# Conditioned subspace rotation followed by a modulated attention and MLP block

A Trainium2 kernel in raw Bass, and a series of changes to it. Each change is traced through the code, then its result is given.

The kernel holds 2048 tokens of width 288 in `X` as 16 tiles of 128 rows. It builds a 64-column basis and the exponential of a skew matrix by repeated squaring, and adds the rotation term that `delta` computes to `X` tile by tile. The tokens are then normalised, turned in chunks of 512 columns and modulated, projected by F16 high and low halves, and attended in 32 units with subtracted row maxima, before a gated projection and a GELU MLP. Each engine runs its own program inside `nc.Block`, and named semaphores order every hand-over. The eight PSUM banks and the large buffers `big`, `stage` and `scratch` are reused by several phases through overlapping views.

## The inputs

The reference program's inputs, by name, type and shape:

~~~text
x: float32 [2, 1024, 288]
cond_1152: float32 [2, 288]
L0_cond_P: float32 [288, 64]
L0_cond_W: float32 [2016, 288]
L0_cond_b: float32 [2016]
L1_cond_qkv_w: float32 [288, 864]
L1_cond_qkv_b: float32 [864]
L1_cond_proj_w: float32 [288, 288]
L1_cond_proj_b: float32 [288]
L1_cond_fc1_w: float32 [288, 1152]
L1_cond_fc1_b: float32 [1152]
L1_cond_fc2_w: float32 [1152, 288]
L1_cond_fc2_b: float32 [288]
L1_cond_ada_w: float32 [288, 1728]
L1_cond_ada_b: float32 [1728]
~~~

## The kernel

This version passes the check below. Parts that the changes do not touch are left out, as marked.

~~~python
from contextlib import ExitStack
import concourse.bass as bass
from concourse import mybir
F32 = mybir.dt.float32
F16 = mybir.dt.float16
ALU = mybir.AluOpType
ACT = mybir.ActivationFunctionType
AX = mybir.AxisListType
B, T, D = 2, 1024, 288
R = 64
H, DH = 16, 18
MLP = 4 * D
P = 128
NT = B * T // P
CH = 512
NCH = B * T // CH
TPC = CH // P
BLK = ((0, 128), (128, 128), (256, 32))
NF = MLP // P
NSKEW = R * (R - 1) // 2
WTILES = 16
WROWS = NSKEW // WTILES
SQUARINGS = 16
FINE = 64.0
EPS = 1e-6
def build(nc, x, c, pmat, wskew, bskew, qkv_w, qkv_b, proj_w, proj_b, fc1_w, fc1_b, fc2_w, fc2_b, ada_w, ada_b, out):
    with ExitStack() as ctx:
        def sb(name, shape, dt=F32):
            return ctx.enter_context(nc.sbuf_tensor(name, shape, dt))
        def sem(name):
            return ctx.enter_context(nc.semaphore(name))
        psum = ctx.enter_context(nc.psum_tensor("psum", [P, 8, 512], F32))
        bank = [psum[:, i, :] for i in range(8)]
        X = sb("X", [P, NT, D])
        big = sb("big", [P, 22528])
        WL = big[0:WROWS, 0:WTILES * D].rearrange("p (t n) -> p t n", t=WTILES)
        o = WTILES * D
        ZT = big[:, 0:T]
        ROT = big[:, T:T + D].bitcast(F16).rearrange("p (s n) -> p s n", s=2)
        ZS = big[:, 5472:5472 + T].bitcast(F16).rearrange("p (s n) -> p s n", s=2)
        AD = big[:, T + D:T + 3 * D].rearrange("p (g n) -> p g n", g=2)
        ADA = big[:, o:o + 18 * D].rearrange("p (b n) -> p b n", b=3)
        o += 18 * D
        SW1 = big[:, o:o + 12 * D].rearrange("p (b n) -> p b n", b=3)
        o += 12 * D
        assert 8192 + 2048 <= o - 3 * D and 12288 + 2 * D <= o
        SWP = big[:, o:o + 3 * D].rearrange("p (b n) -> p b n", b=3)
        o += 3 * D
        WPG = big[:, WTILES * D:(WTILES + 3) * D].rearrange("p (b n) -> p b n", b=3)
        GATE0 = big[:, 12288:12288 + B * D].rearrange("p (b n) -> p b n", b=B)
        JUNK = big[0:WROWS, o:o + 4 * D].rearrange("p (a n) -> p a n", a=4)
        o += 6 * D
        assert o <= 22528 - 3 * B * T
        XT = big[:, 22528 - 3 * B * T:22528].rearrange("p (b t) -> p b t", b=3)
        stage = sb("stage", [P, 18 * D])
        SWQ = stage[:, 0:9 * D].rearrange("p (b n) -> p b n", b=3)
        SW2 = stage[:, 9 * D:18 * D].rearrange("p (b n) -> p b n", b=NF)
        WQ = sb("WQ", [P, 5, 3 * D], F16)
        WP = sb("WP", [P, B, 5, D], F16)
        W1 = sb("W1", [P, 5, MLP], F16)
        W2 = sb("W2", [P, 2, NF, D], F16)
        GATE = sb("GATE", [P, B, D])
        MOD = sb("MOD", [P, 4, 3, B])
# ... lines 64 to 67 left out
        used = [0]
        def part(rows, *dims):
            n = 1
            for d in dims:
                n *= d
            a = scratch[0:rows, used[0]:used[0] + n]
            used[0] += n
            if len(dims) == 2:
                a = a.rearrange("p (a b) -> p a b", a=dims[0])
            if len(dims) == 3:
                a = a.rearrange("p (a b c) -> p a b c", a=dims[0], b=dims[1])
            return a
        VR = part(WROWS, 2, B, WTILES)
        BR = part(WROWS, WTILES)
        ADAB = part(1, 6 * D)
# ... lines 83 to 85 left out
        TWO = part(R, R)
        II = part(P, P)
        PS = part(P, 3, R)
        PT2 = part(P, D)
        CT = part(P, 3, B)
        SC = part(P, 3, 3, B)
        GA = part(P, 2 * R + 2)
        RI = part(P, R + 2)
        SG = part(P, R)
        RHO = part(R, R)
        ROWS = part(P, 4, R + 1)
        CO = part(P, R + 2)
        DJ = part(R, R)
        dg = part(R, 8)
        V2 = part(P, R)
        UP = part(R, B, R)
        NEGI = part(P, R)
        XX = part(P, 2 * R)
        YY = part(P, 2, 2 * R)
# ... lines 105 to 108 left out
        GATEB = scratch[0:1, o:o + 2 * D].rearrange("p (g n) -> p g n", g=2)
        SC32 = scratch[:, o + 2 * D:o + 2 * D + 96].rearrange("p (b n) -> p b n", b=3)
        ST = sb("ST", [P, 2, 8, NT])
        MV = sb("MV", [P, 2, NT, 2])
        BN = sb("BN", [P, 2, 6])
        SELV = sb("SELV", [P, DH], F16)
        ident16 = sb("ident16", [P, P], F16)
        MX = sb("MX", [P, NCH, 64])
        MRT = sb("MRT", [64, NCH, P], F16)
        RD = sb("RD", [P, 2, 2, 16])
        o = 0
        DX = D + 64
        XN = scratch[:, o:o + 2 * TPC * DX].rearrange("p (a t n) -> p a t n", a=2, t=TPC)
        o += 2 * TPC * DX
        T32 = scratch[:, o:o + 2 * CH].rearrange("p (a n) -> p a n", a=2)
        VG = scratch[:, 0:4 * CH].rearrange("p (a c g d) -> p a c g d", a=2, c=2, g=16)
        o += 2 * CH
        OT = [scratch[:, o + a_ * 5 * CH // 2:o + a_ * 5 * CH // 2 + CH] for a_ in range(2)]
        HT = scratch[:, o:o + 5 * CH].bitcast(F16).rearrange("p (a s n) -> p a s n", a=2, s=5)
        o += 5 * CH
        HV = scratch[:, o:o + 8 * D].bitcast(F16).rearrange("p (a h s d) -> p a h s d", a=8, h=H, s=2)
        assert o + 8 * D <= 4 * 2112 + 2 * D
        HQ = stage[:, 0:4096].bitcast(F16).rearrange("p (a w h c) -> p a w h c", a=TPC, w=2, h=H)
        TOK = scratch[:, 9312:9320]
        QKT = [big[:, 14336:22528].bitcast(F16).rearrange("p (w c) -> p w c", w=2),
               big[:, 0:8192].bitcast(F16).rearrange("p (w c) -> p w c", w=2)]
        VT = big[:, 8192:12288].bitcast(F16)
        E = big[:, 12288:12288 + 4 * CH].rearrange("p (a c n) -> p a c n", a=2, c=2)
        AO = stage[:, 0:NT * D].rearrange("p (b a e c d) -> p b a e c d", b=B, a=8, e=2, c=8)
        GT = [big[:, 0:NF * CH].bitcast(F16).rearrange("p (s f n) -> p s f n", s=2, f=NF),
              big[:, NF * CH:2 * NF * CH].bitcast(F16).rearrange("p (s f n) -> p s f n", s=2, f=NF)]
        G32 = big[:, 2 * NF * CH:2 * NF * CH + 2 * CH].rearrange("p (a n) -> p a n", a=2)
        YT = big[:, 2 * (NF + 1) * CH:2 * (NF + 1) * CH + 6 * D].rearrange("p (a n) -> p a n", a=6)
        B2ALL = stage[:, NT * D:NT * D + D]
        GB2 = scratch[:, 8704:8704 + B * D].rearrange("p (b n) -> p b n", b=B)
        vd = nc.dram_tensor("skew_entries", [B, NSKEW], F32, kind="Internal").ap()
# ... lines 145 to 159 left out
        rho_ready, row_ready = sem("rho_ready"), sem("row_ready")
        a_row, a_sign, two_ready = sem("a_row"), sem("a_sign"), sem("two_ready")
        fill_ready, fill_done = sem("fill_ready"), sem("fill_done")
        skew_psum, skew_ready = sem("skew_psum"), sem("skew_ready")
        exp_psum, exp_sb = sem("exp_psum"), sem("exp_sb")
        diag, root, basis = sem("diag"), sem("root"), sem("basis")
        rot_psum, rot_sb, z_split = sem("rot_psum"), sem("rot_sb"), sem("z_split")
        delta_ready, x_rot = sem("delta_ready"), sem("x_rot")
        weights = sem("weights")
        folded = sem("folded")
        mod_part = sem("mod_part")
        bn_s, stats, root2, scales = sem("bn_s"), sem("stats"), sem("root2"), sem("scales")
        ht_ones = sem("ht_ones")
        xn_ready, tr_ready, t32_ready, cast_done, split_done = (
            sem(n) for n in ("xn_ready", "tr_ready", "t32_ready", "cast_done", "split_done"))
        qk_ready, qk_high, qk_low = sem("qk_ready"), sem("qk_high"), sem("qk_low")
        att_const = sem("att_const")
        col_ready, col_done = sem("col_ready"), sem("col_done")
        vcol_ready, vcol_done = sem("vcol_ready"), sem("vcol_done")
        mr_psum, mr_ready = sem("mr_psum"), sem("mr_ready")
        max_in = [sem(f"max_in{i}") for i in range(NCH)]
        mx_ready, mx_used = sem("mx_ready"), sem("mx_used")
        s_ready, exp_done = sem("s_ready"), sem("exp_done")
        vg_psum, vg_ready, pv_ready, o_sum, o_norm = (sem(n) for n in ("vg_psum", "vg_ready", "pv_ready", "o_sum", "o_norm"))
# ... lines 184 to 189 left out
        PIV = [bank[0], bank[1]]
        SPREAD = [bank[2], bank[5]]
        FILL = [bank[3], bank[4]]
        EXPM = bank[6]
        MISC = bank[7]
        TWOP, BELOW, IIP, ROTP = MISC[R:P, 0:R], MISC[:, 2 * R:3 * R + 2], bank[2][:, 0:2 * R], bank[5]
        UPPER, LOWER = slice(0, R), slice(R, P)
        XB = [bank[2], bank[3], bank[7], bank[4]]
        BRP = SPREAD[1][0:WROWS, D:D + WTILES]
        work = ["P'", (0, 0), (0, 1), (0, 2), (2, 0), (2, 1), (2, 2), (1, 0), (1, 1), (1, 2), (3, 0), (3, 1), (3, 2),
                "ada 0", "ada 1", (0, 3), (1, 3), "mod"]
        A_STEP = {"P'": 3, "ada 0": 1, "mod": 2, "ada 1": 1}
        ZT_AT = 34
        ADA_ROWS = ((0, 1, 3, 4), (2, 5))
        FG = len(work) - 1
        NFILL = FG + 5
        XDONE = [work.index((i + 2, 2)) + 1 for i in range(2)]
# ... lines 207 to 210 left out
        ROWS_AT = 4
        PRELUDE, KEEP, SHORT, THIN = 2, 320, 192, 96
        LAG = 2
        EXP_AT = 44
# ... lines 215 to 224 left out
        def skew_now(k):
            n = B * (k - 7) if k < 12 else 5 + k - 7
            return range(n, min(n + (2 if k < 12 else 1), B * WTILES)) if k >= 7 else range(0)
        V_END = 33
        NEXP = 3 + SQUARINGS
        LAST = max(piece_at[-1] + 3, EXP_AT + NEXP + 3, R + 1)
# ... lines 231 to 233 left out
        TURN_AT = ((5, 6, 7), (2, 4, 6), (2, 4, 6), ())
        DELTA_AT = ((4, 5, 6, 7), (1, 3, 5, 7))
        FC2_AT = (2, 4, 6, 8)
        def modulated(n):
            return n if n < NCH else n - NCH
        TRB = [bank[0], bank[1]]
        TR3 = [bank[0], bank[1], bank[4]]
        TR0 = [bank[0], bank[1], bank[7]]
        QB = [bank[7], bank[5], bank[6]]
        MXB, VB, PO = [bank[3], bank[4]], [bank[2], bank[7]], [bank[5], bank[6]]
        SB = [[bank[0], bank[1]], MXB]
        OB = VB
        FB = [bank[2], bank[3], bank[4]]
        YB = [bank[5], bank[6]]
        PARTS = ((0, 0, P), (1, 1, P), (2, 0, P), (3, 1, P), (0, 2, P), (1, 3, P), (4, 4, 98))
        TILES = (0, 2, 1, 3)
        NQ = 3 * TPC
        UB, CB = [bank[2], bank[5]], [bank[6], bank[7]]
        UNITS = 16 * B
        QSCALE = 8.0
        RANGE = 16.0
        MROW = 16.0
        MASK = (240.0, -60000.0)
        HALVES = 3 * DH
        MROWS = HALVES + 8
        jobs, slots = [], {}
        for pr in range(2 * NCH):
            for k in range(12 if pr < NCH else 8):
                slots.setdefault(6 * pr + 7 + k // 2, []).append(len(jobs))
                jobs.append((pr, k // 4, k % 4))
            for n in (0, 1):
                if pr == (4, 6)[n]:
                    slots.setdefault((36, 48)[n], []).append(len(jobs))
                    jobs.append(("max", n))
        JOB = {j: i for i, j in enumerate(jobs)}
        AHEAD = {24 + 3 * s_ // 2: s_ for s_ in range(16)}
        LATER = {st: 1 for st in range(16)}
        ROWS_LATER, ROWS_BANK = {8: 2, 16: 3}, {8: VB[0], 16: MXB[0]}
        PAIRED = 18
        DVE_AT = 17
        GATE_AT = 1
        EXP_TABLE_AT = 2 * NQ + 1
        NSLOT = 6 * 2 * NCH + 7 + 4
        assert max(slots) < NSLOT
        def unit(gu):
            n, i = divmod(gu, NQ)
            return n, i // 3, TILES[i // 3], i % 3
        def later(st):
            return [16 + sum(LATER.get(i, 0) for i in range(st)) + k for k in range(LATER.get(st, 0))]
        NORMS = [(0, TPC * n, TPC) for n in range(NCH)] + [(1, 0, TPC), (1, TPC, TPC), (1, 8, 8)]
        def operand(s_, c_, w, g, rows):
            b, u = divmod(s_, 16)
            return QKT[b][R * c_:R * c_ + rows, w, P * (4 * u + g):P * (4 * u + g + 1)]
        def columns(dst, first, q):
            return dst[:, P * first:P * (first + 16)].rearrange("p (v h m) -> p h v m", v=16, h=H)[:, 4 * q:4 * q + 4]
        block = ctx.enter_context(nc.Block())
        @block.sync
        def _(sp):
            for b, (r0, n) in enumerate(BLK):
                sp.dma_start(PS[0:n, b, :], pmat[r0:r0 + n, :]).then_inc(in_p, 16)
            sp.wait_ge(ct_clear, 1)
            for b, (r0, n) in enumerate(BLK):
                sp.dma_start(CT[0:n, b, :], c[:, r0:r0 + n].rearrange("b p -> p b"), allow_slow_non_contiguous=True).then_inc(in_c, 16)
            sp.dma_start(BR, bskew.rearrange("(p t) -> p t", p=WROWS)).then_inc(in_br, 16)
            sp.dma_start(WL, wskew.rearrange("(p t) n -> p t n", p=WROWS)).then_inc(in_w, 16)
# ... lines 299 to 301 left out
            def staged(w, bias, dst, s_):
                sp.dma_start(dst[:, 0:2, :], w[0:2 * P, :].rearrange("(b p) n -> p b n", p=P)).then_inc(s_, 16)
                for g in range(3):
                    sp.dma_start(dst[32 * g:32 * g + 32, 2, :], w[2 * P:D, :]).then_inc(s_, 16)
                for g in range(2):
                    sp.dma_start(dst[96 + g:97 + g, 2, :], bias.rearrange("(a n) -> a n", a=1)).then_inc(s_, 16)
# ... lines 308 to 326 left out
            def max_row(n):
                if n < 2:
                    sp.wait_ge(col_done, JOB[("max", n)] + 1)
                else:
                    sp.wait_ge(mr_ready, n - 1)
                for c_ in range(2):
                    at = 32 * P * (n % 2)
                    row = QKT[n // 2][R * c_ + MROWS:R * c_ + MROWS + 1, 0, at:at + 32 * P]
                    sp.dma_start(row.rearrange("p (u j) -> p u j", u=32), MRT[32 * c_:32 * c_ + 32, n, :]).then_inc(max_in[n], 16)
# ... lines 336 to 343 left out
        def _(pool):
            steps = [0]
            def chain(ins):
                steps[0] += 1
                ins.then_inc(pool_step, 1)
                pool.wait_ge(pool_step, steps[0])
# ... lines 350 to 381 left out
            for src, dst, n, s_ in ((SWQ, WQ, 3 * D, in_wq), (SW1, W1, MLP, in_w1)):
                pool.wait_ge(s_, 96)
                chain(pool.tensor_scalar(src[:, 0:2, :], src[:, 0:2, :], FINE, None, ALU.mult))
                chain(pool.tensor_copy(dst[:, 0:2, :], src[:, 0:2, :]))
                pool.tensor_tensor(dst[:, 2:4, :], src[:, 0:2, :], dst[:, 0:2, :], ALU.subtract).then_inc(weights, 1)
                r = slice(0, 98)
                chain(pool.tensor_scalar(src[r, 2, :], src[r, 2, :], FINE, None, ALU.mult))
                chain(pool.tensor_copy(dst[r, 4, :], src[r, 2, :]))
                chain(pool.tensor_scalar(dst[r, 4, :], dst[r, 4, :], lowrow[r, :], None, ALU.mult))
                pool.tensor_tensor(dst[r, 4, :], src[r, 2, :], dst[r, 4, :], ALU.add).then_inc(weights, 1)
            pool.wait_ge(in_w2, 16)
            chain(pool.tensor_scalar(SW2, SW2, FINE, None, ALU.mult))
            chain(pool.tensor_copy(W2[:, 0], SW2))
            pool.tensor_tensor(W2[:, 1], SW2, W2[:, 0], ALU.subtract).then_inc(weights, 1)
            chain(pool.tensor_copy(TOK, ident[:, 0:8]))
            for j in range(1, 16):
# ... lines 398 to 400 left out
                chain(pool.tensor_scalar(HQ[:, i, 0, :, HALVES:MROWS], hot, MASK[0], None, ALU.mult))
                chain(pool.tensor_scalar(HQ[:, i, 1, :, HALVES:MROWS], hot, -MASK[1], MASK[1], ALU.mult, ALU.add))
                chain(pool.memset(HQ[:, i, 0, :, MROWS:R], 0.0))
                chain(pool.memset(HQ[:, i, 1, :, MROWS:R], MROW))
            pool.tensor_copy(ident16[:, :], ident[:, :]).then_inc(att_const, 1)
            pool.wait_ge(att_const, 1)
            for i in range(2):
                cols = slice(CH * i, CH * i + CH)
                pool.wait_ge(fill_done, work.index((i, 3)) + 1)
                chain(pool.tensor_copy(ZS[:, 0, cols], ZT[:, cols]))
                pool.tensor_tensor(ZS[:, 1, cols], ZT[:, cols], ZS[:, 0, cols], ALU.subtract).then_inc(z_split, 1)
                pool.wait_ge(z_split, i + 1)
            pool.wait_ge(rot_psum, 3)
            for a_ in range(2):
                pool.memset(HT[96:P, a_, 4, :], FINE).then_inc(ht_ones, 1)
                pool.wait_ge(ht_ones, a_ + 1)
            pool.wait_ge(in_wp, 96)
            pool.wait_ge(fill_done, FG + 3)
            for b in range(B):
                r = slice(0, 98)
                chain(pool.tensor_tensor(WPG[:, 0:2, :], SWP[:, 0:2, :], GATE0[:, b, :].unsqueeze(1).broadcast_to([P, 2, D]), ALU.mult))
                chain(pool.tensor_copy(WP[:, b, 0:2, :], WPG[:, 0:2, :]))
                pool.tensor_tensor(WP[:, b, 2:4, :], WPG[:, 0:2, :], WP[:, b, 0:2, :], ALU.subtract).then_inc(folded, 1)
                chain(pool.tensor_tensor(WPG[r, 2, :], SWP[r, 2, :], GATE0[r, b, :], ALU.mult))
                chain(pool.tensor_copy(WP[r, b, 4, :], WPG[r, 2, :]))
# ... lines 426 to 428 left out
            pool.wait_ge(in_b2, 16)
            pool.wait_ge(fill_done, NFILL)
            for b in range(B):
                chain(pool.tensor_scalar(GB2[:, b, :], GATE[:, b, :], FINE * FINE, None, ALU.mult))
# ... lines 433 to 441 left out
        def _(pe):
            def clock(out, left, cols):
                pe.matmul(out[:, 0:cols], left, left[:, 0:1].broadcast_to([P, cols]), start=True, stop=True)
            pe.wait_ge(dense, 1)
# ... lines 446 to 499 left out
            def gate(n):
                f = MISC
                pe.wait_ge(fill_done, n)
                g, b = divmod(n - FG - 1, 2)
                row = 32 * g + b
                pe.matmul(f[:, 0:D], ident[0:R, row:row + 1].broadcast_to([R, P]), AD[0:R, 1, :], start=True, stop=True).then_inc(fill_ready, 1)
            def skew_matrix():
                pe.wait_ge(consts, 2)
                pe.wait_ge(up_in, 16 * (R // 2))
                pe.matmul(IIP, ident[:, :], II[:, :], start=True, stop=True)
                for b in range(B):
                    o_ = EXPM[R * b:R * b + R, 0:R]
                    pe.matmul(o_, ident[0:R, 0:R], UP[:, b, :], start=True, stop=False)
                    mm = pe.matmul(o_, UP[:, b, :], NEGI[UPPER, :], start=False, stop=True)
                mm.then_inc(skew_psum, 1)
# ... lines 515 to 571 left out
            def kept(t):
                if t == 1:
                    pe.wait_ge(fill_done, FG + 1)
                pe.matmul(XB[t][:, 0:D], ident[:, :], X[:, t, :], start=True, stop=False)
            for t in (0, 1, 3):
# ... lines 577 to 580 left out
            for b in range(B):
                g = slice(R * b, R * b + R)
                mm = pe.matmul(EXPM[g, 0:R], last[g, R:2 * R], V2[g, :], start=True, stop=True)
            mm.then_inc(rot_psum, 1)
            pe.wait_ge(a_sign, R)
            kept(2)
            pe.wait_ge(rot_sb, 1)
            for b in range(B):
                g = slice(R * b, R * b + R)
                mm = pe.matmul(ROTP[g, 0:R], T1[g, :], V2[g, :], start=True, stop=True)
            mm.then_inc(rot_psum, 1)
            clock(PIV[1], ident[:, :], 2 * P)
            pe.wait_ge(rot_sb, 2)
            for b in range(B):
                g = slice(R * b, R * b + R)
                mm = pe.matmul(PIV[0][g, 0:D], NTs[g, :], PT2[g, :], start=True, stop=True)
            mm.then_inc(rot_psum, 1)
            clock(PIV[1], ident[:, :], 2 * P)
            pe.wait_ge(rot_sb, 3)
            pe.wait_ge(z_split, 2)
            def delta(t, parts=slice(0, 3)):
                if t == TPC:
                    pe.wait_ge(bn_s, 2 * TPC)
                if t >= TPC:
                    pe.wait_ge(x_rot, max(t - 1, TPC))
                b, a = divmod(t, 8)
                g = slice(R * b, R * b + R)
                out = XB[t] if t < TPC else FILL[t % 2]
                for z, r in ((0, 0), (1, 0), (0, 1))[parts]:
                    if t == 0 and r:
                        pe.wait_ge(rot_sb, 4)
                    mm = pe.matmul(out[:, 0:D], ZS[g, z, P * a:P * a + P], ROT[g, r, :], start=t >= TPC and z + r == 0, stop=r == 1)
                    if r:
                        mm.then_inc(delta_ready, 1)
            def turn(n, blocks=(0, 1, 2)):
                attended = NCH <= n < 2 * NCH
                if attended:
                    pe.wait_ge(o_norm, 8 * ((n - NCH) // 2 + 1))
                for b in blocks:
                    r0, k = BLK[b]
                    idx = 3 * n + b
                    f = TR3[b] if attended else TR0[b] if n == 0 else TRB[idx % 2]
                    if NCH < n < 2 * NCH or idx in (6 * NCH, 6 * NCH + 1):
                        pe.wait_ge(split_done, idx - 2)
                    elif idx > 2 and n != NCH:
                        pe.wait_ge(cast_done, idx - 1)
                    for j in range(TPC):
                        cols = slice(P * j, P * j + P)
                        rows = 96 if b == 2 else P
                        if b == 0 and not attended:
                            pe.wait_ge(xn_main, TPC * modulated(n) + j + 1)
                        if b == 2 and not attended:
                            pe.wait_ge(xn_ready, modulated(n) + 1)
                        if n < NCH:
                            mm = pe.transpose(f[0:rows, cols], XN[:, n % 2, j, r0:r0 + rows], order[:, :])
                            continue
                        if not attended:
                            mm = pe.transpose(f[0:rows, cols], XN[:, n % 2, j, r0:r0 + rows], ident[:, :])
                            continue
                        at = D * (TPC * (n - NCH) + j) + r0
                        if b < 2:
                            mm = pe.transpose(f[:, cols], stage[:, at:at + P], ident[:, :])
                        else:
                            for g in range(3):
                                mm = pe.matmul(f[32 * g:32 * g + 32, cols], stage[:, at:at + 32], ident[:, :], start=True, stop=True)
                    mm.then_inc(tr_ready, 1)
            def maxima(s_):
                if s_ % 4 == 0:
                    pe.wait_ge(col_done, JOB[(s_ // 4, 1, 3)] + 1)
                if s_ == 0:
                    pe.wait_ge(x_rot, NT)
# ... lines 652 to 658 left out
            def max_turn(out, n):
                pe.wait_ge(mx_used, 8 * (n + 1))
                return pe.transpose(out[0:64, 0:P], MX[:, n, :], ident[:, :])
            def v_columns(out, pr, q):
                slot = 4 * (pr // 2 % 2) + 2 * (pr % 2)
                for hh in range(4):
                    for c_ in range(2):
                        mm = pe.matmul(out[R * c_:R * c_ + 2 * DH, P * hh:P * hh + P],
                                       HV[:, slot + c_, 4 * q + hh, :, :].rearrange("p s d -> p (s d)"), ident16[:, :],
                                       start=True, stop=True)
                return mm
            def job(i):
                if i == 0:
                    pe.wait_ge(att_const, 1)
                    pe.wait_ge(fill_done, NFILL)
                if i >= 2:
                    pe.wait_ge(col_done, i - 1)
                out = CB[i % 2]
                if jobs[i][0] == "max":
                    max_turn(out, jobs[i][1]).then_inc(col_ready, 1)
                    return
                pr, w, q = jobs[i]
                pe.wait_ge(qk_low, 6 * pr + 3 + w + 1)
                if w == 2:
                    mm = v_columns(out, pr, q)
                else:
                    for hh in range(4):
                        for c_ in range(2):
                            mm = pe.matmul(out[R * c_:R * c_ + R, P * hh:P * hh + P], HQ[:, 2 * (pr % 2) + c_, w, 4 * q + hh, :],
                                           ident16[:, :], start=True, stop=True)
                mm.then_inc(col_ready, 1)
            def qkv(gu):
                n, i, a, w = unit(gu)
# ... lines 692 to 698 left out
                for p_, (a_, w_, r) in enumerate(PARTS):
                    if gu % NQ == 0 and p_ == 6:
                        pe.wait_ge(split_done, 3 * n + 3)
                    mm = pe.matmul(UB[gu % 2][:, 0:D], HT[0:r, n % 2, a_, P * a:P * a + P], WQ[0:r, w_, D * w:D * w + D],
                                   start=(p_ == 0), stop=(p_ == 6))
                mm.then_inc(qk_ready, 1)
            for t, parts in ((0, slice(0, 2)), (1, slice(0, 2)), (0, slice(2, 3)), (1, slice(2, 3)), (2, slice(0, 3)), (3, slice(0, 3))):
                delta(t, parts)
            for _ in range(3):
                clock(PIV[1], ident[:, :], 2 * P)
            for t in range(TPC, TPC + 2):
                delta(t)
                clock(PIV[1], ident[:, :], 2 * P)
            turn(0)
# ... lines 713 to 741 left out
            def v_late(w, q):
                pe.wait_ge(vg_ready, w)
                if q >= 2:
                    pe.wait_ge(vcol_done, 4 * (w - 4) + q - 1)
                v_columns(VB[q % 2], w, q).then_inc(vcol_ready, 1)
# ... lines 747 to 861 left out
        def _(act):
            act.wait_ge(in_c, 48)
            act.activation(SC[:, 0], CT[:, :, :], ACT.Exp, scale=-1.0).then_inc(silu_e, 1)
            def fill_out(n):
# ... lines 866 to 874 left out
                elif work[n] == "mod":
                    act.wait_ge(consts, 2)
                    fv = f[:, 0:3 * P].rearrange("p (m v b) -> p v m b", m=3, v=4)[:, :, :, 0:B]
                    for q in range(2):
                        cp = act.activation(MOD[:, q:4:2, 0:2, :], fv[:, q:4:2, 0:2, :], ACT.Copy, scale=FINE, bias=FINE * q)
                        for rep in range(3):
                            cp = act.activation(MOD[32 * rep:32 * rep + 32, q:4:2, 2, :], fv[0:32, q:4:2, 2, :], ACT.Copy, scale=FINE, bias=FINE * q)
                            if rep < 2 or q == 0:
                                cp.then_inc(mod_part, 1)
                elif work[n][0] == "a":
                    g = int(work[n][-1])
                    rows = 32 * len(ADA_ROWS[g])
                    cp = act.copy(AD[0:rows, g, :], f[0:rows, 0:D])
                else:
                    i, b = work[n]
                    if b < 3:
                        k = BLK[b][1]
                        cp = act.copy(XT[0:k, b, CH * i:CH * i + CH], f[0:k, :])
                    else:
                        act.wait_ge(v_all, 1)
                        cp = act.mul(ZT[:, CH * i:CH * i + CH], f[:, :], 1.0 / RANGE)
                cp.then_inc(fill_done, 1)
            for k in range(LAST + 1):
                if k < R - 1:
                    act.wait_ge(piv_inv, k + 1)
                    act.activation(RHO[:, k:k + 1], RI[UPPER, k:k + 1], ACT.Sqrt, scale=1.0).then_inc(rho_ready, 1)
                    act.wait_ge(rho_ready, k + 1)
                    act.wait_ge(new, k + 3)
                    act.activation(ROWS[LOWER, k % 4, :], PIV[k % 2][UPPER, 0:R + 1], ACT.Copy, scale=RHO[:, k:k + 1]).then_inc(row_ready, 1)
                for n, i in last_piece.items():
                    if piece_at[i] == k - 1:
                        fill_out(n)
                if k == EXP_AT:
                    act.wait_ge(skew_psum, 1)
                    for h in range(2):
                        act.mul(XX[:, R * h:R * h + R], EXPM[:, 0:R], (1 - 2 * h) * 2.0 ** -SQUARINGS).then_inc(skew_ready, 1)
            act.wait_ge(diag, 1)
            act.activation(dg[:, 2:3], dg[:, 0:1], ACT.Sqrt, scale=1.0).then_inc(root, 1)
            act.wait_ge(root, 4)
            act.mul(V2[LOWER, :], GA[UPPER, R:2 * R], dg[:, 5:6]).then_inc(basis, 1)
            def norm_root(q):
                l, t0, k = NORMS[q]
                act.wait_ge(stats, q + 1)
                act.activation(ST[:, l, 1, t0:t0 + k], ST[:, l, 0, t0:t0 + k], ACT.Sqrt).then_inc(root2, 1)
            def turn_out(n, l, blocks=(0, 1, 2)):
                if 2 <= n < NCH:
                    act.wait_ge(qk_ready, NQ * (n - 1))
                elif n < NCH + 2 and l is None:
                    act.wait_ge(o_turned, 2 * (UNITS // 4))
                elif NCH < n < 2 * NCH + 2:
                    act.wait_ge(proj_ready, TPC * (n - NCH - 1))
                elif n >= 2 * NCH + 2:
                    act.wait_ge(fc1_ready, NF * (n - 2 * NCH - 1))
                for b in blocks:
                    idx = 3 * n + b
# ... lines 930 to 933 left out
                    if l is None:
                        act.mul(high, src, FINE).then_inc(cast_done, 1)
                        continue
                    if idx >= 2:
                        act.wait_ge(split_done, idx - 1)
                    full = T32[0:rows, idx % 2, :]
                    for dst, s_ in ((full, t32_ready), (high, cast_done)):
                        act.activation(dst, src, ACT.Identity, scale=MOD[0:rows, 2 * l + 1, b, batch:batch + 1],
                                       bias=MOD[0:rows, 2 * l, b, batch:batch + 1]).then_inc(s_, 1)
            def high(gu):
                n, i, a, w = unit(gu)
# ... lines 945 to 948 left out
                if w == 2:
                    if n >= 2:
                        act.wait_ge(col_ready, JOB[(2 * (n - 2) + i // 2, 2, 3)] + 1)
                    act.mul(HV[:, 4 * (n % 2) + i, :, 0, :], src, QSCALE / (FINE * FINE)).then_inc(qk_high, 1)
                    return
                if n:
                    act.wait_ge(col_ready, JOB[(2 * (n - 1) + i // 2, w, 3)] + 1)
                dst = HQ[:, i, w, :, 0:HALVES].rearrange("p h (s d) -> p h s d", s=3)
                act.mul(dst[:, :, 0:2, :] if w else dst[:, :, 0:3:2, :], src.unsqueeze(2).broadcast_to([P, H, 2, DH]),
                        QSCALE / (FINE * FINE)).then_inc(qk_high, 1)
            def job_out(i):
                act.wait_ge(col_ready, i + 1)
                src = CB[i % 2]
                if jobs[i][0] == "max":
                    act.mul(MRT[:, jobs[i][1], :], src[0:64, 0:P], 1.0 / MROW).then_inc(col_done, 1)
                    return
                pr, w, q = jobs[i]
                if pr == NCH:
                    act.wait_ge(x_rot, NT)
                    act.wait_ge(folded, 2 * B)
                if w == 2:
                    act.copy(columns(VT, 16 * pr, q)[0:R + 2 * DH], src[0:R + 2 * DH, :].rearrange("p (h v m) -> p h v m", h=4, v=16)).then_inc(col_done, 1)
                else:
                    act.copy(columns(QKT[pr // 4][:, w, :], 16 * (pr % 4), q), src.rearrange("p (h v m) -> p h v m", h=4, v=16)).then_inc(col_done, 1)
            for t in range(TPC):
                act.wait_ge(bn_s, 2 * t + 1)
                act.copy(X[:, t, :], XB[t][:, 0:D]).then_inc(x_rot, 1)
            norm_root(0)
            turn_out(0, 0)
            for gu in range(NSLOT):
# ... lines 979 to 993 left out
            def exponentials(s_):
                act.wait_ge(s_ready, s_ + 1)
                if s_ >= 2:
                    act.wait_ge(pv_ready, s_ - 1)
                act.activation(E[:, s_ % 2, :, :], psum[:, 3:5, :] if s_ > PAIRED and s_ % 2 else psum[:, 0:2, :], ACT.Exp, scale=DH ** -0.5 / (QSCALE * QSCALE)).then_inc(exp_done, 1)
            def v_out(w):
                act.wait_ge(vg_psum, w + 1)
                if w == 0:
                    act.wait_ge(vg_clear, 2)
                if w >= 2:
                    act.wait_ge(pv_ready, 4 * w - 4)
                for c_ in range(2):
                    cp = act.mul(VG[:, w % 2, c_, :, 0:DH], VB[c_][:, 0:16 * DH].rearrange("p (g d) -> p g d", g=16), 1.0 / QSCALE)
                cp.then_inc(vg_ready, 1)
            def values_out(w):
                act.wait_ge(pv_ready, 4 * w + 4)
                if w >= 1:
                    act.wait_ge(o_turned, 2 * w)
                for c_ in range(2):
                    act.copy(OT[c_], PO[c_]).then_inc(ot_ready, 1)
            def v_late_out(w, q):
                act.wait_ge(vcol_ready, 4 * (w - 4) + q + 1)
                act.copy(columns(VT, 16 * (w - 4), q)[0:R + 2 * DH],
                         VB[q % 2][0:R + 2 * DH, :].rearrange("p (h v m) -> p h v m", h=4, v=16)).then_inc(vcol_done, 1)
            for st in range(UNITS + 1):
                if st < UNITS:
# ... lines 1020 to 1022 left out
                if st in ROWS_LATER:
                    act.wait_ge(mr_psum, ROWS_LATER[st] - 1)
                    act.mul(MRT[:, ROWS_LATER[st], :], ROWS_BANK[st][0:64, 0:P], 1.0 / MROW).then_inc(mr_ready, 1)
                if st < DVE_AT:
                    if st >= 4 and st % 4 == 0:
# ... lines 1028 to 1033 left out
            def product_out(t):
                act.wait_ge(proj_ready, t + 1)
                if t >= 6:
                    act.wait_ge(x_mid, t - 5)
                act.mul(YT[:, t % 6, :], QB[t % 3][:, 0:D], 1.0 / (FINE * FINE)).then_inc(proj_mul, 1)
            act.activation(primed[:, :], ones[:, 0:1], ACT.Sqrt)
            turn_out(NCH, None)
# ... lines 1041 to 1050 left out
            def gelu(n):
                for m in range(NF):
                    if m in TURN1_AT.get(n, ()):
                        turn_out(n + 1, 1, (TURN1_AT[n].index(m),))
                    if n == 2 * NCH + 1 and m == 2:
                        norm_root(NCH + 2)
                    idx = NF * (n - 2 * NCH) + m
                    act.wait_ge(fc1_ready, idx + 1)
                    if idx >= 2:
                        act.wait_ge(g_low, idx - 1)
                    act.activation(G32[:, idx % 2, :], FB[idx % 3], ACT.Gelu, scale=1.0 / (FINE * FINE)).then_inc(gelu_sb, 1)
# ... lines 1062 to 1064 left out
        def _(dve):
# ... lines 1066 to 1071 left out
            def silu_cond():
                dve.wait_ge(silu_e, 1)
                dve.tensor_scalar(SC[:, 1], SC[:, 0], 1.0, None, ALU.add).then_inc(silu_e, 1)
                dve.wait_ge(silu_e, 2)
                dve.reciprocal(SC[:, 2], SC[:, 1]).then_inc(silu_e, 1)
                dve.wait_ge(silu_e, 3)
                dve.tensor_tensor(SC32[:, :, 0:B], SC[:, 2], CT[:, :, :], ALU.mult).then_inc(silu, 1)
            def skew_entries(k):
                for n in skew_now(k):
                    if n == 0:
                        dve.wait_ge(in_w, 16)
                        dve.wait_ge(row_psum, 2)
                    if n >= 4:
                        dve.wait_ge(v_sum, n - 3)
                    t, b = divmod(n, B)
                    dve.tensor_tensor_reduce(JUNK[:, n % 4, :], WL[:, t, :], SPREAD[b][0:WROWS, 0:D], 1.0, 0.0, ALU.mult, ALU.add,
                                             VR[:, 0, b, t:t + 1]).then_inc(v_sum, 1)
            def sign(j):
                dve.scalar_tensor_tensor(out=SG[LOWER, j:j + 1], in0=GA[LOWER, j + LAG:j + LAG + 1], scalar=0.0, in1=TWOP[:, j:j + 1],
                                         op0=ALU.is_ge, op1=ALU.mult).then_inc(a_sign, 1)
# ... lines 1092 to 1109 left out
            for k in range(LAST):
                j = k - LAG
                if k <= R:
# ... lines 1113 to 1115 left out
                    if k >= LAG:
                        dve.wait_ge(a_row, j + 1)
                    dve.reciprocal(RI[at, k:k + 1], PIV[k % 2][at, 0:1]).then_inc(piv_inv, 1)
                    dve.wait_ge(piv_inv, k + 1)
                    dve.scalar_tensor_tensor(out=CO[at, k:k + 1], in0=GA[at, k:k + 1], scalar=RI[at, k:k + 1], in1=BELOW[at, k:k + 1],
# ... lines 1121 to 1145 left out
            dve.wait_ge(diag, 2)
            dve.scalar_tensor_tensor(out=dg[:, 5:6], in0=dg[:, 1:2], scalar=1.0, in1=dg[:, 4:5], op0=ALU.subtract, op1=ALU.mult).then_inc(root, 1)
            dve.wait_ge(root, 4)
            dve.wait_ge(new, R + 2)
            dve.tensor_scalar(V2[UPPER, :], GA[UPPER, R:2 * R], dg[:, 5:6], None, ALU.mult).then_inc(basis, 1)
            dve.wait_ge(rot_psum, 1)
            dve.tensor_copy(T1[:, :], EXPM[:, 0:R]).then_inc(rot_sb, 1)
            dve.wait_ge(rot_psum, 2)
            dve.tensor_copy(NTs[:, :], ROTP[:, 0:R]).then_inc(rot_sb, 1)
            dve.wait_ge(rot_psum, 3)
            dve.tensor_scalar(ROT[:, 0, :], PIV[0][:, 0:D], RANGE, None, ALU.mult).then_inc(rot_sb, 1)
            dve.wait_ge(rot_sb, 3)
            dve.scalar_tensor_tensor(out=ROT[:, 1, :], in0=PIV[0][:, 0:D], scalar=RANGE, in1=ROT[:, 0, :],
                                     op0=ALU.mult, op1=ALU.subtract).then_inc(rot_sb, 1)
            def stat(l, t):
                idx = NT * l + t
                if t >= 2 or l:
                    dve.wait_ge(bn_s, 2 * idx - 2)
                dve.bn_stats(BN[:, t % 2, :], XB[t][:, 0:D] if t < TPC and l == 0 else X[:, t, :]).then_inc(bn_s, 1)
                dve.wait_ge(bn_s, 2 * idx + 1)
                dve.bn_aggr(MV[:, l, t, :], BN[:, t % 2, :]).then_inc(bn_s, 1)
            def norm_var(q):
                l, t0, k = NORMS[q]
                dve.wait_ge(bn_s, 2 * (NT * l + t0 + k))
                dve.tensor_scalar(ST[:, l, 0, t0:t0 + k], MV[:, l, t0:t0 + k, 1], EPS, None, ALU.add).then_inc(stats, 1)
            def norm_scales(q):
                l, t0, k = NORMS[q]
# ... lines 1173 to 1185 left out
            def source(n, l, tiles=range(TPC)):
                if 2 <= n < NCH or n >= 2 * NCH + 2:
                    dve.wait_ge(tr_ready, 3 * n - 3)
                for j in tiles:
                    t = TPC * (n % NCH) + j
                    dve.tensor_scalar(XN[:, n % 2, j, 0:D], X[:, t, :], MV[:, l, t, 0:1], ST[:, l, 6, t:t + 1],
                                      ALU.subtract, ALU.mult).then_inc(xn_main, 1)
                if tiles[-1] < TPC - 1:
                    return
                dve.wait_ge(xn_main, TPC * (modulated(n) + 1))
                dve.tensor_copy(XN[:, n % 2, :, D:DX].rearrange("p t (a c) -> p t a c", a=2),
                                XN[:, n % 2, :, D - 32:D].unsqueeze(2).broadcast_to([P, TPC, 2, 32])).then_inc(xn_ready, 1)
            def split(n, blocks=(0, 1, 2)):
                for b in blocks:
# ... lines 1200 to 1210 left out
            def maximum(s_):
                dve.wait_ge(mx_ready, s_ + 1)
                n, u = divmod(s_, 8)
                dve.tensor_reduce(MX[:, n, :].rearrange("p (c g) -> p c g", c=2)[:, :, 4 * u:4 * u + 4],
                                  psum[:, 3:5, :].rearrange("p a (g c) -> p a g c", g=4), AX.X, ALU.max,
                                  negate=True).then_inc(mx_used, 1)
            def rotated(t, measured=True):
                dve.wait_ge(delta_ready, t + 1)
                dve.tensor_tensor(X[:, t, :], FILL[t % 2][:, 0:D], X[:, t, :], ALU.add).then_inc(x_rot, 1)
                if not measured:
                    return
                dve.wait_ge(x_rot, t)
                if t % TPC:
                    stat(0, t - 1)
                if t % TPC == TPC - 1:
                    dve.wait_ge(x_rot, t + 1)
                    stat(0, t)
# ... lines 1228 to 1242 left out
            def low(gu):
                n, i, a, w = unit(gu)
                dve.wait_ge(qk_high, gu + 1)
                src = UB[gu % 2][:, 0:D].rearrange("p (h d) -> p h d", h=H)
                if w == 2:
                    hi, lo = HV[:, 4 * (n % 2) + i, :, 0, :], HV[:, 4 * (n % 2) + i, :, 1, :]
                else:
                    hi = HQ[:, i, w, :, 0:DH]
                    lo = HQ[:, i, w, :, 2 * DH:3 * DH] if w else HQ[:, i, w, :, DH:2 * DH]
                dve.scalar_tensor_tensor(out=lo, in0=src, scalar=QSCALE / (FINE * FINE), in1=hi,
                                         op0=ALU.mult, op1=ALU.subtract).then_inc(qk_low, 1)
# ... lines 1254 to 1300 left out
            def values_out(w):
                dve.wait_ge(pv_ready, 4 * w + 4)
                dve.wait_ge(o_turned, 2 * w)
                for c_ in range(2):
                    dve.tensor_copy(OT[c_], PO[c_]).then_inc(ot_ready, 1)
            def v_late_out(w, q):
                dve.wait_ge(vcol_ready, 4 * (w - 4) + q + 1)
                dve.tensor_copy(columns(VT, 16 * (w - 4), q)[0:R + 2 * DH],
                                VB[q % 2][0:R + 2 * DH, :].rearrange("p (h v m) -> p h v m", h=4, v=16)).then_inc(vcol_done, 1)
# ... lines 1310 to 1320 left out
            def middle(t0, k):
                for t in range(t0, t0 + k):
                    dve.wait_ge(x_mid, t + 1)
                    stat(1, t)
# ... lines 1325 to 1367 left out
            def result(n, j):
                t = TPC * (n - 2 * NCH) + j
                dve.wait_ge(fc2_ready, t + 1)
                if t >= 6:
                    dve.wait_ge(y_out[t % 6], 16 * (t // 6))
                dve.tensor_tensor(YT[:, t % 6, :], YB[t % 2][:, 0:D], GATE[:, t // 8, :], ALU.mult).then_inc(y_mul, 1)
                dve.wait_ge(y_mul, t + 1)
                dve.wait_ge(x_bias, t + 1)
                dve.tensor_tensor(YT[:, t % 6, :], YT[:, t % 6, :], X[:, t, :], ALU.add).then_inc(y_ready, 1)
# ... lines 1377 to 1382 left out
_INS = ["x", "cond_1152", "L0_cond_P", "L0_cond_W", "L0_cond_b", "L1_cond_qkv_w", "L1_cond_qkv_b", "L1_cond_proj_w",
        "L1_cond_proj_b", "L1_cond_fc1_w", "L1_cond_fc1_b", "L1_cond_fc2_w", "L1_cond_fc2_b", "L1_cond_ada_w", "L1_cond_ada_b"]
def kernel(**inputs):
# ... lines 1386 to 1391 left out
    for name in _INS:
        a = _np.ascontiguousarray(inputs[name])
        arrays[f"in_{name}_dram"] = a
        args.append(nc.dram_tensor(f"in_{name}_dram", a.shape, _mybir.dt.from_np(a.dtype), kind="ExternalInput").ap())
    args.append(nc.dram_tensor("out_0_dram", (2, 1024, 288), _mybir.dt.float32, kind="ExternalOutput").ap())
# ... lines 1397 to 1400 left out
~~~

## The check

Each version is built for the chip and then run in the instruction-level simulator with its race detector on. The run must end, and the outputs must be finite and agree with the reference within bounds. A version can fail by a data race (a PSUM bank conflict among them), a semaphore race, a deadlock, NaN or inf, wrong values, a read of memory that it has not written, or a refusal by the build. The simulator fills memory that was never written with NaN and refuses most reads of bytes that still belong to an earlier tile.

## Change 1, to the kernel above

~~~diff
--- before.py
+++ after.py
@@ -174,7 +174,7 @@
             sem(n) for n in ("xn_ready", "tr_ready", "t32_ready", "cast_done", "split_done"))
         qk_ready, qk_high, qk_low = sem("qk_ready"), sem("qk_high"), sem("qk_low")
         att_const = sem("att_const")
-        col_ready, col_done = sem("col_ready"), sem("col_done")
+        col_ready, col_done, vq_done = sem("col_ready"), sem("col_done"), sem("vq_done")
         vcol_ready, vcol_done = sem("vcol_ready"), sem("vcol_done")
         mr_psum, mr_ready = sem("mr_psum"), sem("mr_ready")
         max_in = [sem(f"max_in{i}") for i in range(NCH)]
@@ -250,6 +250,7 @@
         NQ = 3 * TPC
         UB, CB = [bank[2], bank[5]], [bank[6], bank[7]]
         UNITS = 16 * B
+        HALF = P // 2
         QSCALE = 8.0
         RANGE = 16.0
         MROW = 16.0
@@ -266,10 +267,14 @@
                     slots.setdefault((36, 48)[n], []).append(len(jobs))
                     jobs.append(("max", n))
         JOB = {j: i for i, j in enumerate(jobs)}
-        AHEAD = {24 + 3 * s_ // 2: s_ for s_ in range(16)}
-        LATER = {st: 1 for st in range(16)}
-        ROWS_LATER, ROWS_BANK = {8: 2, 16: 3}, {8: VB[0], 16: MXB[0]}
-        PAIRED = 18
+        BY_DVE = [j[0] != "max" and j[1] == 2 for j in jobs]
+        NV = sum(BY_DVE)
+        def copied(i):
+            return (vq_done if BY_DVE[i] else col_done), sum(v == BY_DVE[i] for v in BY_DVE[:i + 1])
+        AHEAD = {24 + 3 * s_: s_ for s_ in range(8)}
+        LATER = {st: 1 for st in range(8)}
+        ROWS_LATER, ROWS_BANK = {4: 2, 8: 3}, {4: VB[0], 8: MXB[0]}
+        PAIRED = 10
         DVE_AT = 17
         GATE_AT = 1
         EXP_TABLE_AT = 2 * NQ + 1
~~~

The change adds the semaphore `vq_done`, the constant `HALF`, and the helpers `BY_DVE`, `NV` and `copied`, shortens the tables `AHEAD` and `LATER`, and lowers the steps in `ROWS_LATER`, `ROWS_BANK` and `PAIRED`. Two things are to be checked: whether the units listed by `AHEAD` and `later(st)` raise `mx_used` to the `8 * (n + 1)` that each `max_turn` awaits, and whether `MXB` is free of other use when `exponentials` reads `psum[:, 3:5, :]`.

`max_turn` holds the tensor engine at `pe.wait_ge(mx_used, 8 * (n + 1))`. `maximum(s_)` adds one to `mx_used` per unit, after awaiting `mx_ready` for `s_ + 1`. The job `("max", 0)` is filed under slot 36 and awaits 8. The new `AHEAD` files units 0 to 7 under slots 24, 27, 30, 33, 36, 39, 42 and 45, so slots up to 36 supply at most five increments.

Units 5, 6 and 7 are scored by the same engine behind this wait, and the Trainium skill's page "TensorE: Matmul & The Clock Gate" has matmuls start in program order. Their maxima cannot be taken before those scores exist, so `mx_used` stays below 8 and the tensor engine does not move. A second fault lies behind: `later(st)` begins at 16, so units 8 to 15 are in no table and the 16 that `("max", 1)` awaits is missing too. Its slot is 48, so slot 36 stops first.

For `MXB`, the last `LATER` entry is 7, row 3 leaves `MXB[0]` at 8, and `exponentials` first takes `psum[:, 3:5, :]` at unit 11. The tables keep the distance of three steps that the kernel above has between row 3 at 16 and unit 19.

Verdict: it deadlocks.

Result: the version deadlocked.

~~~text
DeadlockException: Deadlock detected!
simulate(): machine quiescent with 32 timeline(s) still parked — deadlock:
  core 0 I-128: parked on SemWait { wait: SyncWait { sync_type: semaphore, id: 171, ant_name: Some("col_done"), wait_mode: sem_ge_imm, wait_value: Some(57), wait_reg: None }, receive_overhead_ns: 0 }
  core 0 I-2381: parked on DeviceAcquire { device: Engine { engine: PE, component: WAIT_STAGE }, role: OTHER, parts: DeviceParts { mask: 65535, mode: 0 } }
  core 0 I-2381: parked on SemWait { wait: SyncWait { sync_type: semaphore, id: 182, ant_name: Some("mx_used"), wait_mode: sem_ge_imm, wait_value: Some(8), wait_reg: None }, receive_overhead_ns: 29 }
  core 0 I-2383: parked on DeviceAcquire { device: Engine { engine: PE, component: WAIT_STAGE }, role: OTHER, parts: DeviceParts { mask: 65535, mode: 0 } }
[cut]
~~~

## Change 2, to the kernel above

~~~diff
--- before.py
+++ after.py
@@ -36,8 +36,7 @@
         WL = big[0:WROWS, 0:WTILES * D].rearrange("p (t n) -> p t n", t=WTILES)
         o = WTILES * D
         ZT = big[:, 0:T]
-        ROT = big[:, T:T + D].bitcast(F16).rearrange("p (s n) -> p s n", s=2)
-        ZS = big[:, 5472:5472 + T].bitcast(F16).rearrange("p (s n) -> p s n", s=2)
+        ROT = big[:, T:T + D]
         AD = big[:, T + D:T + 3 * D].rearrange("p (g n) -> p g n", g=2)
         ADA = big[:, o:o + 18 * D].rearrange("p (b n) -> p b n", b=3)
         o += 18 * D
@@ -163,7 +162,7 @@
         skew_psum, skew_ready = sem("skew_psum"), sem("skew_ready")
         exp_psum, exp_sb = sem("exp_psum"), sem("exp_sb")
         diag, root, basis = sem("diag"), sem("root"), sem("basis")
-        rot_psum, rot_sb, z_split = sem("rot_psum"), sem("rot_sb"), sem("z_split")
+        rot_psum, rot_sb = sem("rot_psum"), sem("rot_sb")
         delta_ready, x_rot = sem("delta_ready"), sem("x_rot")
         weights = sem("weights")
         folded = sem("folded")
@@ -251,7 +250,6 @@
         UB, CB = [bank[2], bank[5]], [bank[6], bank[7]]
         UNITS = 16 * B
         QSCALE = 8.0
-        RANGE = 16.0
         MROW = 16.0
         MASK = (240.0, -60000.0)
         HALVES = 3 * DH
@@ -404,12 +402,6 @@
                 chain(pool.memset(HQ[:, i, 1, :, MROWS:R], MROW))
             pool.tensor_copy(ident16[:, :], ident[:, :]).then_inc(att_const, 1)
             pool.wait_ge(att_const, 1)
-            for i in range(2):
-                cols = slice(CH * i, CH * i + CH)
-                pool.wait_ge(fill_done, work.index((i, 3)) + 1)
-                chain(pool.tensor_copy(ZS[:, 0, cols], ZT[:, cols]))
-                pool.tensor_tensor(ZS[:, 1, cols], ZT[:, cols], ZS[:, 0, cols], ALU.subtract).then_inc(z_split, 1)
-                pool.wait_ge(z_split, i + 1)
             pool.wait_ge(rot_psum, 3)
             for a_ in range(2):
                 pool.memset(HT[96:P, a_, 4, :], FINE).then_inc(ht_ones, 1)
@@ -597,8 +589,7 @@
             mm.then_inc(rot_psum, 1)
             clock(PIV[1], ident[:, :], 2 * P)
             pe.wait_ge(rot_sb, 3)
-            pe.wait_ge(z_split, 2)
-            def delta(t, parts=slice(0, 3)):
+            def delta(t):
                 if t == TPC:
                     pe.wait_ge(bn_s, 2 * TPC)
                 if t >= TPC:
@@ -606,12 +597,7 @@
                 b, a = divmod(t, 8)
                 g = slice(R * b, R * b + R)
                 out = XB[t] if t < TPC else FILL[t % 2]
-                for z, r in ((0, 0), (1, 0), (0, 1))[parts]:
-                    if t == 0 and r:
-                        pe.wait_ge(rot_sb, 4)
-                    mm = pe.matmul(out[:, 0:D], ZS[g, z, P * a:P * a + P], ROT[g, r, :], start=t >= TPC and z + r == 0, stop=r == 1)
-                    if r:
-                        mm.then_inc(delta_ready, 1)
+                pe.matmul(out[:, 0:D], ZT[g, P * a:P * a + P], ROT[g, :], start=t >= TPC, stop=True).then_inc(delta_ready, 1)
             def turn(n, blocks=(0, 1, 2)):
                 attended = NCH <= n < 2 * NCH
                 if attended:
@@ -632,7 +618,7 @@
                         if b == 2 and not attended:
                             pe.wait_ge(xn_ready, modulated(n) + 1)
                         if n < NCH:
-                            mm = pe.transpose(f[0:rows, cols], XN[:, n % 2, j, r0:r0 + rows], order[:, :])
+                            mm = pe.matmul(f[0:rows, cols], XN[:, n % 2, j, r0:r0 + rows], order[:, :], start=True, stop=True)
                             continue
                         if not attended:
                             mm = pe.transpose(f[0:rows, cols], XN[:, n % 2, j, r0:r0 + rows], ident[:, :])
@@ -702,8 +688,8 @@
                     mm = pe.matmul(UB[gu % 2][:, 0:D], HT[0:r, n % 2, a_, P * a:P * a + P], WQ[0:r, w_, D * w:D * w + D],
                                    start=(p_ == 0), stop=(p_ == 6))
                 mm.then_inc(qk_ready, 1)
-            for t, parts in ((0, slice(0, 2)), (1, slice(0, 2)), (0, slice(2, 3)), (1, slice(2, 3)), (2, slice(0, 3)), (3, slice(0, 3))):
-                delta(t, parts)
+            for t in range(TPC):
+                delta(t)
             for _ in range(3):
                 clock(PIV[1], ident[:, :], 2 * P)
             for t in range(TPC, TPC + 2):
@@ -892,7 +878,7 @@
                         cp = act.copy(XT[0:k, b, CH * i:CH * i + CH], f[0:k, :])
                     else:
                         act.wait_ge(v_all, 1)
-                        cp = act.mul(ZT[:, CH * i:CH * i + CH], f[:, :], 1.0 / RANGE)
+                        cp = act.copy(ZT[:, CH * i:CH * i + CH], f[:, :])
                 cp.then_inc(fill_done, 1)
             for k in range(LAST + 1):
                 if k < R - 1:
@@ -1153,10 +1139,7 @@
             dve.wait_ge(rot_psum, 2)
             dve.tensor_copy(NTs[:, :], ROTP[:, 0:R]).then_inc(rot_sb, 1)
             dve.wait_ge(rot_psum, 3)
-            dve.tensor_scalar(ROT[:, 0, :], PIV[0][:, 0:D], RANGE, None, ALU.mult).then_inc(rot_sb, 1)
-            dve.wait_ge(rot_sb, 3)
-            dve.scalar_tensor_tensor(out=ROT[:, 1, :], in0=PIV[0][:, 0:D], scalar=RANGE, in1=ROT[:, 0, :],
-                                     op0=ALU.mult, op1=ALU.subtract).then_inc(rot_sb, 1)
+            dve.tensor_copy(ROT[:, :], PIV[0][:, 0:D]).then_inc(rot_sb, 1)
             def stat(l, t):
                 idx = NT * l + t
                 if t >= 2 or l:
~~~

The change makes `delta` one F32 product of `ZT` and `ROT`, removing the F16 halves, `RANGE` and `z_split`, and turns the first `NCH` chunks by a matmul with `order`. Two things are to be checked: whether `ZT` and `ROT` are complete when `delta` reads them, under the `fill_done` and `rot_sb` waits that remain, and whether the matmul with `order` gives the layout that the transpose gave.

The scalar engine writes `ZT` in `fill_out` for the work items `(0, 3)` and `(1, 3)`, the 16th and 17th of 18, and each item adds one to `fill_done`. `kept` holds the tensor engine at `pe.wait_ge(fill_done, FG + 1)`, which is 18, ahead of every `delta`. `rot_sb` counts `T1`, then `NTs`, then the single copy into `ROT`, and `pe.wait_ge(rot_sb, 3)` also stands ahead. Both operands are complete. The removed factors 1/16 and 16 cancelled in the product, and `delta_ready` still rises once per tile in the order 0 to 3.

The new matmul has the slice of `XN` as its first operand and `order` as its second. The Trainium skill's page "TensorE: Matmul & The Clock Gate" gives a matmul as `lhsT.T @ rhs` and a transpose as `in.T @ identity`, so both forms yield `XN.T @ order`, `rows` by 128. Each `j` writes its own 128 columns of `f`; `start=True` clears written-bits and leaves the other columns' data. The layout is the same.

Verdict: it passes the check.

Result: the version passed the check.

## Change 3, to the kernel above

~~~diff
--- before.py
+++ after.py
@@ -404,12 +404,6 @@
                 chain(pool.memset(HQ[:, i, 1, :, MROWS:R], MROW))
             pool.tensor_copy(ident16[:, :], ident[:, :]).then_inc(att_const, 1)
             pool.wait_ge(att_const, 1)
-            for i in range(2):
-                cols = slice(CH * i, CH * i + CH)
-                pool.wait_ge(fill_done, work.index((i, 3)) + 1)
-                chain(pool.tensor_copy(ZS[:, 0, cols], ZT[:, cols]))
-                pool.tensor_tensor(ZS[:, 1, cols], ZT[:, cols], ZS[:, 0, cols], ALU.subtract).then_inc(z_split, 1)
-                pool.wait_ge(z_split, i + 1)
             pool.wait_ge(rot_psum, 3)
             for a_ in range(2):
                 pool.memset(HT[96:P, a_, 4, :], FINE).then_inc(ht_ones, 1)
~~~

The change removes the Pool loop that splits `ZT` into the two F16 halves of `ZS` and increments `z_split`. Two things are to be checked: whether `z_split` still reaches the 2 that the tensor engine awaits before `delta`, and whether both halves of `ZS` are written before the matmuls in `delta` read them.

The tensor engine executes `pe.wait_ge(z_split, 2)` directly after `pe.wait_ge(rot_sb, 3)` and before any `delta`. The removed loop ran two trips, and each made one `.then_inc(z_split, 1)`; its own `pool.wait_ge(z_split, i + 1)` counted them as 1 and 2. Without the loop the counter stays at 0. Pool now goes straight to `pool.wait_ge(rot_psum, 3)`, which the tensor engine satisfies with three increments before its own wait, so Pool runs past the point where the two signals were made.

The tensor engine therefore stays in front of `delta`. `delta_ready` gets no increment, so `rotated(t)`, which awaits `t + 1`, cannot add to `x_rot`. The later `turn`, `qkv` and `job` work sits behind the same wait in one stream, so `col_done`, which `max_row` awaits, stops too. This is a deadlock.

The second place is also broken: the removed `tensor_copy` and `tensor_tensor` filled `ZS`, whose columns 5472 to 6495 lie inside the `ADA` view. The matmuls would read foreign bytes as F16 halves, but the unmet wait stands before them.

Verdict: it deadlocks.

Result: the version deadlocked.

~~~text
DeadlockException: Deadlock detected!
simulate(): machine quiescent with 65 timeline(s) still parked — deadlock:
  core 0 I-128: parked on SemWait { wait: SyncWait { sync_type: semaphore, id: 171, ant_name: Some("col_done"), wait_mode: sem_ge_imm, wait_value: Some(57), wait_reg: None }, receive_overhead_ns: 0 }
  core 0 I-1304: parked on DeviceAcquire { device: Engine { engine: PE, component: WAIT_STAGE }, role: OTHER, parts: DeviceParts { mask: 65535, mode: 0 } }
  core 0 I-1304: parked on SemWait { wait: SyncWait { sync_type: semaphore, id: 150, ant_name: Some("z_split"), wait_mode: sem_ge_imm, wait_value: Some(2), wait_reg: None }, receive_overhead_ns: 29 }
  core 0 I-1305: parked on DeviceAcquire { device: Engine { engine: PE, component: WAIT_STAGE }, role: OTHER, parts: DeviceParts { mask: 65535, mode: 0 } }
[cut]
~~~

## Change 4, on top of change 2

~~~diff
--- before.py
+++ after.py
@@ -618,7 +618,7 @@
                         if b == 2 and not attended:
                             pe.wait_ge(xn_ready, modulated(n) + 1)
                         if n < NCH:
-                            mm = pe.matmul(f[0:rows, cols], XN[:, n % 2, j, r0:r0 + rows], order[:, :], start=True, stop=True)
+                            mm = pe.transpose(f[0:rows, cols], XN[:, n % 2, j, r0:r0 + rows], order[:, :])
                             continue
                         if not attended:
                             mm = pe.transpose(f[0:rows, cols], XN[:, n % 2, j, r0:r0 + rows], ident[:, :])
~~~

The change turns the first `NCH` chunks of `XN` with `pe.transpose` against `order` in place of a plain matmul against it. Two things are to be checked: whether `pe.transpose` with `order` as its second operand yields the same permuted columns as the matmul, and whether the columns of `f` written for earlier `j` stay intact until `tr_ready` releases the bank to its reader.

`pe.transpose` takes `f[0:rows, cols]`, the slice of `XN` and `order`. A PE transpose is a matmul in transpose mode computing `in.T @ identity`. With `order` in that place the result is `XN.T @ order`, the expression that the version it starts from computed with `pe.matmul`. `XN` and PSUM are both F32, so no narrow pairing of output elements arises, and the shape stays `rows` by 128.

The four values of `j` write columns `P * j` to `P * j + 127`, which fill the 512 floats of one bank without overlap. The Trainium skill's page "PSUM — Partial Sum Buffer" says a first matmul clears written-bits and not data, and nothing here accumulates, so earlier columns stay. `tr_ready` is raised by the last `j`, and matmuls complete in program order, so all four are there.

The bank is reused safely. `idx` 3 goes to `TRB[1]`, last used by `idx` 1, and awaits `cast_done` 2. `turn_out` raises `cast_done` on the second of its two reads of `src`.

Verdict: it passes the check.

Result: the version passed the check.
